# Moving the second-layer bias from a selector matmul to the evacuation add, with renumbered semaphore counts and finer waits in the late base build

A Trainium2 kernel in raw Bass, reviewed for correctness before it was run.

## The reference

~~~python
import numpy as np
import jax
import jax.numpy as jnp
def _softmax(x, axis=-1):
    return jax.nn.softmax(x, axis=axis)
def _gelu(x):
    return jax.nn.gelu(x, approximate=True)
def _silu(x):
    return jax.nn.silu(x)
def _sigmoid(x):
    return jax.nn.sigmoid(x)
def _layernorm(x, axis=-1, eps=1e-05):
    m = jnp.mean(x, axis=axis, keepdims=True)
    v = jnp.var(x, axis=axis, keepdims=True)
    return (x - m) / jnp.sqrt(v + eps)
def _scatter_add(tgt, idx, src, axis=0):
    return tgt.at[idx].add(src)
def _segment_sum(src, seg, n):
    return jax.ops.segment_sum(src, seg, n)
kernel_name = 'mk_cond_resid_d2_seqx_r2_cde14d'
def setup_inputs(seed: int=0):
    np.random.seed(seed)
    _w = jnp.asarray
    def _rec_inputs():
        import jax
        import jax.numpy as jnp
        _rk = jax.random.key(seed)
        x = -0.0002928 + 1 * jax.random.normal(jax.random.fold_in(_rk, 1), (8, 1024, 512), jnp.float32)
        _lenS = 1024 - jax.random.randint(jax.random.fold_in(_rk, 7), (8,), 0, max(1, 1024 // 4) + 1, jnp.int32)
        _lenS2 = 1024 - jax.random.randint(jax.random.fold_in(_rk, 8), (8,), 0, max(1, 1024 // 4) + 1, jnp.int32)
        cond_1024 = -0.00356592 + 0.997978 * jax.random.normal(jax.random.fold_in(_rk, 11), (8, 512), jnp.float32)
        return (x, cond_1024)
    x, cond_1024 = _rec_inputs()
    def _L0_cond_setup():
        import jax, jax.numpy as jnp
        import numpy as np
        B, T, D = (128, 32, 512)
        ADA, INTER, RANK = (512, 512, 8)
        LN_EPS = 1e-05
        def _layernorm(x, g, b):
            mu = jnp.mean(x, axis=-1, keepdims=True)
            var = jnp.var(x, axis=-1, keepdims=True)
            return (x - mu) * jax.lax.rsqrt(var + LN_EPS) * g + b
        key = jax.random.key(seed)
        ks = jax.random.split(key, 9)
        return {'x': jax.random.normal(ks[0], (B, T, D), dtype=jnp.float32), 'ada_emb': jax.random.normal(ks[1], (B, ADA), dtype=jnp.float32), 'base_layer': jax.random.normal(ks[2], (D, D), dtype=jnp.float32), 'w1': jax.random.normal(ks[3], (ADA, INTER), dtype=jnp.float32) * 0.02, 'b1': jnp.zeros((INTER,), dtype=jnp.float32), 'w2': jax.random.normal(ks[4], (INTER, 2 * D * RANK), dtype=jnp.float32) * 0.02, 'b2': jnp.zeros((2 * D * RANK,), dtype=jnp.float32), 'ln_g': jnp.ones((ADA,), dtype=jnp.float32), 'ln_b': jnp.zeros((ADA,), dtype=jnp.float32)}
    _L0_cond_all = _L0_cond_setup()
    _L0_cond_in = {k: v for k, v in _L0_cond_all.items() if k in ('base_layer', 'w1', 'b1', 'w2', 'b2', 'ln_g', 'ln_b')}
    del _L0_cond_all
    def _L1_cond_setup():
        import jax, jax.numpy as jnp
        import numpy as np
        IN_FEATURES = 512
        OUT_FEATURES = 512
        BATCH = 32
        SEQ = 512
        EPS = 1e-08
        key = jax.random.key(seed)
        k1, k2, k3 = jax.random.split(key, 3)
        Efou = jax.random.normal(k1, (BATCH, SEQ, IN_FEATURES), dtype=jnp.float32)
        y = jax.random.normal(k2, (BATCH, IN_FEATURES), dtype=jnp.float32)
        weight = jax.random.normal(k3, (IN_FEATURES, OUT_FEATURES), dtype=jnp.float32)
        return {'Efou': Efou, 'y': y, 'weight': weight}
    _L1_cond_all = _L1_cond_setup()
    _L1_cond_in = {k: v for k, v in _L1_cond_all.items() if k in ('weight',)}
    del _L1_cond_all
    return {'x': x, 'cond_1024': cond_1024, 'L0_cond_base_layer': _L0_cond_in['base_layer'], 'L0_cond_w1': _L0_cond_in['w1'], 'L0_cond_b1': _L0_cond_in['b1'], 'L0_cond_w2': _L0_cond_in['w2'], 'L0_cond_b2': _L0_cond_in['b2'], 'L0_cond_ln_g': _L0_cond_in['ln_g'], 'L0_cond_ln_b': _L0_cond_in['ln_b'], 'L1_cond_weight': _L1_cond_in['weight']}
def reference(x, cond_1024, L0_cond_base_layer, L0_cond_w1, L0_cond_b1, L0_cond_w2, L0_cond_b2, L0_cond_ln_g, L0_cond_ln_b, L1_cond_weight):
    import jax
    import jax.numpy as jnp
    def _L0_cond_ref(x, ada_emb, base_layer, w1, b1, w2, b2, ln_g, ln_b):
        import jax, jax.numpy as jnp
        import numpy as np
        B, T, D = (128, 32, 512)
        ADA, INTER, RANK = (512, 512, 8)
        LN_EPS = 1e-05
        def _layernorm(x, g, b):
            mu = jnp.mean(x, axis=-1, keepdims=True)
            var = jnp.var(x, axis=-1, keepdims=True)
            return (x - mu) * jax.lax.rsqrt(var + LN_EPS) * g + b
        b, t, d = x.shape
        ae = _layernorm(ada_emb, ln_g, ln_b)
        h = jax.nn.gelu(ae @ w1 + b1, approximate=False)
        xw = h @ w2 + b2
        x_a, x_b = jnp.split(xw, 2, axis=-1)
        x_a = x_a.reshape(b, d, RANK)
        x_b = x_b.reshape(b, d, RANK)
        layer = base_layer[None, :, :] + jnp.einsum('bdr,bkr->bdk', x_a, x_b)
        out = jnp.einsum('btc,bco->bto', x, layer)
        return x + out
    def _L1_cond_ref(Efou, y, weight):
        import jax, jax.numpy as jnp
        import numpy as np
        IN_FEATURES = 512
        OUT_FEATURES = 512
        BATCH = 32
        SEQ = 512
        EPS = 1e-08
        scale = 1.0 / np.sqrt(np.float32(weight.shape[0]))
        ys = y * scale
        d = jax.lax.rsqrt(jnp.einsum('bi,io->bo', ys * ys, weight * weight) + EPS)
        out = jnp.einsum('bsi,io->bso', Efou * ys[:, None, :], weight) * d[:, None, :]
        return out
    x = x + _L0_cond_ref(x, cond_1024, L0_cond_base_layer, L0_cond_w1, L0_cond_b1, L0_cond_w2, L0_cond_b2, L0_cond_ln_g, L0_cond_ln_b)
    x = x + _L1_cond_ref(x, cond_1024, L1_cond_weight)
    return x
_drawn_inputs = setup_inputs
def setup_inputs(seed=0):
    import zlib
    import numpy as np
    out = dict(_drawn_inputs(seed))
    spreads = {'L0_cond_b1': (0.0, 0.465),
     'L0_cond_b2': (0.0, 0.1),
     'L0_cond_ln_g': (1.0, 0.6),
     'L0_cond_ln_b': (0.0, 0.8)}
    factors = {}
    for name, (base, spread) in spreads.items():
        noise = np.random.default_rng([zlib.crc32(name.encode()), seed]).standard_normal(out[name].shape)
        drawn = base * np.exp(spread * noise) if base else spread * noise
        out[name] = jnp.asarray(drawn.astype(out[name].dtype))
    for name, factor in factors.items():
        out[name] = (out[name] * factor).astype(out[name].dtype)
    return out
~~~

## The kernel before

This version passed the check below.

Parts that the change does not touch are left out, as marked.

~~~python
from contextlib import ExitStack
import concourse.bass as bass
from concourse import mybir
ALU = mybir.AluOpType
ACT = mybir.ActivationFunctionType
F32 = mybir.dt.float32
F32R = mybir.dt.float32r
P = 128
B = 8
T = 1024
D = 512
RANK = 8
KC = D // P
HALVES = 2
TH = T // HALVES
UNITS = 16
STORED = 5
BANKS = 4
RTMP = 2
LN_EPS = 1e-5
D_EPS = 1e-8
YS_SCALE = float(D) ** -0.5
STREAMS = 5
PAIRS = 4
RAW = 6
X_RING = 4
Q_RING = 8
FAST = (1, 3, 5, 7)
STEPS = (("a11", "b11", 0, True), ("a12", "b21", 2, True), ("s2", "t2", 0, False), ("s3", "t3", 2, True),
         ("s1", "t1", 0, False), ("s4", "b22", 0, False), ("a22", "t4", 2, False))
X_QUARTER = {"b11": (0, 0), "b21": (0, 1), "b12": (1, 0), "b22": (1, 1)}
X_LAST = {(0, 0): "t1", (0, 1): "t4", (1, 0): "t3", (1, 1): "b22"}
X_HOME = {"b11": (0, 0), "b21": (0, 1), "b22": (1, 1), "t1": (0, 0), "t3": (1, 0), "t4": (0, 1), "t2": "sum"}
Q_HOME = {"a11": (0, 0), "a12": (0, 1), "a22": (1, 1), "s2": (0, 0), "s3": (1, 0), "s4": (0, 1), "s1": "sum"}
ORDER = (1, 2, 3, 4, 0, 5, 6, 7)
W2_AFTER = {(1, 0): 3, (1, 2): 3, (2, 0): 3, (2, 2): 3, (3, 0): 4}
def cond_residual_kernel(nc, xT, condp, w0T, w0n, w1n, wm, w2u, b2q, out):
    ctx = ExitStack()
    with ctx:
        def sb(name, shape, dt=F32):
            return ctx.enter_context(nc.sbuf_tensor(name, shape, dt))
        def sem(name):
            return ctx.enter_context(nc.semaphore(name))
        base = sb("base", [P, STORED, KC, D])
        w0s = sb("w0s", [P, 2, KC, D], F32R)
        qs = sb("qs", [P, Q_RING, 2, D], F32R)
# ... lines 47 to 55 left out
        ysb = sb("ysb", [P, KC, 64])
        dib = sb("dib", [P, KC, 64])
        ones = sb("ones", [P, P])
        ident = sb("ident", [P, P])
        eye4 = sb("eye4", [P, 4, 4])
        q_sum = sb("q_sum", [P, 2, 2 * P])
        mask = sb("mask", [P, 2, 4])
        cond_prm = sb("cond_prm", [P, KC * B + 3 * KC])
        ys = sb("ys", [P, B, KC])
        dts = sb("dts", [P, B, KC])
        dinv = sb("dinv", [P, B, KC])
        lns = sb("lns", [P, 16, KC * B])
        cond = cond_prm[:, 0:KC * B].rearrange("p (k b) -> p k b", k=KC)
        prm = cond_prm[:, KC * B:].rearrange("p (i k) -> p i k", i=3)
        wms, w1sq, w0raw = base[:, 2], base[:, 3], base[:, 4]
        ysq, ae = [base[:, 1, 2, i * P:(i + 1) * P].rearrange("p (k c) -> p k c", k=KC) for i in range(2)]
        d2_rows, h_rows = base[:, 1, 2, 2 * P:3 * P], base[:, 1, 2, 3 * P:4 * P]
        b2s = base[0:16, 1, 3, :]
        hz = base[:, 3, 0, :].rearrange("p (u k r b) -> p u k r b", u=4, k=KC, r=4)
        d_spread = base[:, 3, 3, :].rearrange("p (k n) -> p k n", k=KC)
        w0nat = base[:, 4]
        asp, csp = qs[:, 4, 0], qs[:, 4, 1]
        perm = qs[:, 5, 0].rearrange("p (o m) -> p o m", o=4)
        sel3 = ysb[:, 0:2].rearrange("p k (q b) -> p (k q) b", b=4)
        sel2 = dib[0:16, 0:2].rearrange("p k c -> p (k c)")
        pairs = stream[:, 0:2].rearrange("p s (q o) n -> p (s q) o n", q=2)
        raw = [xr[:, 0], xr[:, 1], stream[:, 2, 0:2], stream[:, 2, 2:4], stream[:, 3, 0:2], stream[:, 3, 2:4]]
        streams = [stream[:, i] for i in range(4)] + [xr[:].rearrange("p c k n -> p (c k) n")]
        ab, ct, c_part = stream[:, 0, 0], stream[0:64, 0, 1], stream[0:64, 0, 2]
        tiles = [ctx.enter_context(nc.psum_tensor(f"tile{i}", [P, D], F32)) for i in range(BANKS)]
        acc2 = ctx.enter_context(nc.psum_tensor("acc2", [P, D], F32))
        spare = ctx.enter_context(nc.psum_tensor("spare", [P, D], F32))
        aux = [ctx.enter_context(nc.psum_tensor(f"aux{i}", [P, D], F32)) for i in range(2)]
        ranks = [aux[0], aux[1], acc2, spare]
        cond_loaded = sem("cond_loaded")
        w1_loaded = [sem(f"w1_loaded{i}") for i in range(KC)]
        w0_loaded = [sem(f"w0_loaded{i}") for i in range(KC)]
        w0n_loaded = sem("w0n_loaded")
        wm_loaded = sem("wm_loaded")
        b2_loaded = sem("b2_loaded")
        w2_loaded = [sem(f"w2_loaded{i}") for i in range(STREAMS)]
        x_loaded = [sem(f"x_loaded{i}") for i in range(RAW)]
        stored = [sem(f"stored{i}") for i in range(PAIRS)]
        consts_ready = sem("consts_ready")
        pool_step = sem("pool_step")
        mask_ready = sem("mask_ready")
        ys_ready = sem("ys_ready")
# ... lines 103 to 124 left out
        hz_ready = sem("hz_ready")
        acc2_steps = sem("acc2_steps")
        r_used = sem("r_used")
        r_scaled = sem("r_scaled")
# ... lines 129 to 157 left out
        EARLY = STORED * KC
# ... lines 159 to 206 left out
        def q_raw(b, home):
            if home == "sum":
                return q_sum[:]
            i, j = home
            return base[:, (b - 1) % STORED, 2 * j:2 * j + 2, 2 * P * i:2 * P * i + 2 * P]
        def late_fast(b):
            return KC * len([f for f in FAST if STORED <= f <= b])
# ... lines 214 to 218 left out
            if b > STORED:
                engine.wait_ge(r_used, 3 * b)
            elif kc < KC - 1:
                engine.wait_ge(r_used, 3 * (b - 1) + kc + 1)
            else:
                engine.wait_ge(tile_done, b * KC)
        block = ctx.enter_context(nc.Block())
        @block.sync
        def _(sp):
            def load_w2(unit):
                at = unit % STREAMS
                if unit >= STREAMS:
                    sp.wait_ge(acc2_steps, 1 + unit - STREAMS + 1)
                sp.dma_start(streams[at], w2u[unit]).then_inc(w2_loaded[at], 16)
            def load_x(b, h, cp):
                r = raw_no[b, (h, cp)]
                if r >= RAW:
                    sp.wait_ge(x_lo, raw_used[r - RAW])
                else:
                    sp.wait_ge(acc2_steps, 1 + UNITS - 1)
                sp.dma_start(raw[r % RAW], xT[b, h, cp]).then_inc(x_loaded[r % RAW], 16)
            sp.dma_start(cond_prm[:], condp).then_inc(cond_loaded, 16)
            sp.dma_start(w1s[:, 0], w1n[:, 0]).then_inc(w1_loaded[0], 16)
            sp.dma_start(w1s[:, 1], w1n[:, 1]).then_inc(w1_loaded[1], 16)
            sp.dma_start(w0raw[:, 1], w0T[:, 1]).then_inc(w0_loaded[1], 16)
            for kc in range(2, KC):
                sp.dma_start(w1s[:, kc], w1n[:, kc]).then_inc(w1_loaded[kc], 16)
            for kc in range(2, KC):
                sp.dma_start(w0raw[:, kc], w0T[:, kc]).then_inc(w0_loaded[kc], 16)
            sp.dma_start(wms, wm).then_inc(wm_loaded, 16)
            sp.dma_start(b2s, b2q).then_inc(b2_loaded, 16)
            for unit in range(UNITS):
                load_w2(unit)
            sp.wait_ge(w0_lo, KC)
            sp.dma_start(w0nat, w0n).then_inc(w0n_loaded, 16)
            def store_block(b, name, slot):
                h, oh = int(name[2]) - 1, int(name[1]) - 1
                sp.wait_ge(block_out, dve_no[b, name, 1])
                sp.dma_start(out[b, h, oh], pairs[:, slot]).then_inc(stored[slot], 16)
            for b in range(B):
                load_x(b, 0, 0)
# ... lines 260 to 270 left out
            if B - 1 in FAST:
                store_block(B - 1, "c11", 0)
                store_block(B - 1, "c22", 2)
                for m in range(2):
                    sp.wait_ge(block_out, dve_no[B - 1, "c21", m])
                    sp.dma_start(out[B - 1, 0, 1, :, m:m + 1], pairs[:, 1, m:m + 1]).then_inc(stored[1], 16)
            for i in range(PAIRS):
                sp.wait_ge(stored[i], 16 * (B + (i == (1 if B - 1 in FAST else PAIRS - 1))))
        @block.gpsimd
        def _(pool):
            nc.gpsimd.memset(ones[:], 1.0).then_inc(pool_step, 1)
            nc.gpsimd.memset(base[:, 1, 2, 0:2 * P], 0.0).then_inc(pool_step, 1)
            nc.gpsimd.memset(sel3, 0.0).then_inc(pool_step, 1)
            nc.gpsimd.memset(eye4[:], 0.0).then_inc(pool_step, 1)
            pool.wait_ge(pool_step, 4)
            nc.gpsimd.affine_select(out=ident[:], in_=ones[:], compare_op=ALU.is_equal, fill=0.0, base=0,
                                    pattern=[[-1, P]], channel_multiplier=1).then_inc(consts_ready, 1)
            nc.gpsimd.affine_select(out=sel3, in_=sel3, compare_op=ALU.not_equal, fill=1.0, base=0,
                                    pattern=[[-4, 32], [-1, 4]], channel_multiplier=1).then_inc(consts_ready, 1)
            nc.gpsimd.affine_select(out=eye4[:], in_=eye4[:], compare_op=ALU.not_equal, fill=1.0, base=0,
                                    pattern=[[-1, 4], [1, 4]], channel_multiplier=0).then_inc(consts_ready, 1)
            nc.gpsimd.affine_select(out=sel2, in_=ones[0:16, :], compare_op=ALU.is_ge, fill=0.0, base=0,
                                    pattern=[[1, P]], channel_multiplier=-8).then_inc(pool_step, 1)
            pool.wait_ge(pool_step, 5)
            nc.gpsimd.affine_select(out=sel2, in_=sel2, compare_op=ALU.is_ge, fill=0.0, base=7,
                                    pattern=[[-1, P]], channel_multiplier=8).then_inc(consts_ready, 1)
            pool.wait_ge(consts_ready, 4)
            for c in range(2):
                for g in range(2):
                    for q in range(2):
                        src = ident[:, q * 64:(q + 1) * 64].rearrange("p (r b) -> p r b", b=B)[:, :, 4 * g:4 * g + 4]
                        dst = perm[:, 2 * c + g].rearrange("p (u v r b) -> p u v r b", u=2, v=2, b=4)
                        for i in range(2):
                            at = dst[:, q, i] if c else dst[:, i, q]
                            nc.gpsimd.tensor_copy(at, src).then_inc(perm_ready, 1)
            pool.wait_ge(mask_ready, 1)
            for b in range(B):
                if b < 4:
                    pool.wait_ge(squared, 1)
                else:
                    pool.wait_ge(squared, 2)
                if b == 2:
                    pool.wait_ge(tile_done, EARLY)
                elif b > 2:
                    pool.wait_ge(ac_done, keep(b - 2, KC - 1))
                nc.gpsimd.tensor_scalar(amk[:, b % 2], asq[:, b // 4].bitcast(F32), mask[:, 0, b % 4:b % 4 + 1], None,
                                        ALU.mult).then_inc(amk_ready, 1)
        @block.scalar
        def _(act):
            nc.scalar.dma_start(w0raw[:, 0], w0T[:, 0]).then_inc(w0_loaded[0], 16)
            act.wait_ge(pool_step, 1)
            nc.scalar.activation(lns[:, 15, 0:1], ones[:, 0:1], ACT.Sqrt)
            def w0_high(kc):
                act.wait_ge(w0_eyed, kc + 1)
# ... lines 325 to 329 left out
            def evacuate_base(b, chunks=range(KC)):
                for cc in chunks:
                    act.wait_ge(tile_done, b * KC + cc + 1)
                    nc.scalar.copy(base[:, b, cc, :], tiles[cc][:]).then_inc(bank_free, 1)
            def w1_square(kc):
                act.wait_ge(w1_loaded[kc], 16)
# ... lines 336 to 384 left out
            def q_high(b, q):
# ... lines 386 to 407 left out
                nc.scalar.copy(to, src).then_inc(p_hi, 1)
            act.wait_ge(ab_ready, 1)
            act.wait_ge(perm_ready, 16)
            nc.scalar.copy(asp[0:64, :], ab[64:128, :]).then_inc(a_hi, 1)
            nc.scalar.copy(asp[64:128, :], ab[64:128, :]).then_inc(a_hi, 1)
            evacuate_base(3)
            r_high(4, 3)
# ... lines 415 to 446 left out
            def plain_batch(b):
# ... lines 448 to 462 left out
                if n in FAST:
                    if late:
                        x_high(n, "b11")
                        x_high(n, "b21")
                        for cc in range(KC):
                            act.wait_ge(ac_done, keep(n, cc))
                            nc.scalar.copy(base[:, (n - 1) % STORED, cc], ranks[cc][:]).then_inc(late_kept, 1)
                    q_high(n, "a11")
                    q_high(n, "a12")
# ... lines 472 to 530 left out
        def _(dve):
# ... lines 532 to 556 left out
            dve.wait_ge(ys_ready, 1)
            dve.wait_ge(pool_step, 2)
            nc.vector.tensor_tensor(ysq[:, :, 0:B], ys[:].rearrange("p b k -> p k b"),
                                    ys[:].rearrange("p b k -> p k b"), ALU.mult).then_inc(ysq_ready, 1)
# ... lines 561 to 566 left out
            nc.vector.tensor_reduce(over_partitions(13), row(5).rearrange("p (k b) -> p b k", k=KC),
                                    mybir.AxisListType.X, ALU.add).then_inc(sum_done, 1)
            def add_two(kc):
                dve.wait_ge(w0_loaded[kc], 16)
                blk = w0raw[:, kc, kc * P:(kc + 1) * P]
                nc.vector.scalar_tensor_tensor(blk, ident[:], 2.0, blk, ALU.mult, ALU.add).then_inc(w0_eyed, 1)
            def w0_low(kc):
                dve.wait_ge(w0_hi, kc + 1)
                nc.vector.tensor_tensor(w0s[:, 1, kc], w0raw[:, kc], w0s[:, 0, kc].bitcast(F32),
                                        ALU.subtract).then_inc(w0_lo, 1)
            def r_scale(b, kc):
                n = b * KC + kc
                slot = rtmp[:, kc % RTMP]
                if n >= RTMP:
                    dve.wait_ge(r_lo, n + 1 - RTMP)
                scaled = nc.vector.tensor_scalar(slot, w1s[:, kc], ys[:, ORDER[b], kc:kc + 1], None, ALU.mult)
                if b == 0:
# ... lines 584 to 588 left out
                nc.vector.scalar_tensor_tensor(blk, ident[:], dinv[:, ORDER[b], kc:kc + 1], blk, ALU.mult,
                                               ALU.add).then_inc(r_eyed, 1)
            def r_low(b, kc):
                dve.wait_ge(r_hi, b * KC + kc + 1)
                nc.vector.tensor_tensor(rs[:, kc, 1], rtmp[:, kc % RTMP], rs[:, kc, 0].bitcast(F32),
                                        ALU.subtract).then_inc(r_lo, 1)
            def r_build(b):
                r_scale(b, 0)
# ... lines 597 to 602 left out
                r_low(b, 3)
            dve.wait_ge(consts_ready, 1)
            add_two(0)
            dve.wait_ge(w1_loaded[0], 16)
            r_scale(0, 0)
            dve.wait_ge(sum_done, 3)
            step(nc.vector.tensor_scalar(row(2, B), aux[0][:, 64:64 + B], 1.0 / D, LN_EPS, ALU.mult, ALU.add))
            w0_low(0)
            r_low(0, 0)
# ... lines 612 to 617 left out
            step(nc.vector.tensor_tensor(row(7, B), row(6, B), row(5, B), ALU.mult))
            step(nc.vector.scalar_tensor_tensor(row(0, B), row(7, B), 1.5, row(5, B), ALU.add, ALU.mult))
            w0_low(1)
            r_low(0, 1)
# ... lines 622 to 626 left out
            nc.vector.tensor_tensor(ae[:, :, 0:B], by_chunk(9), prm[:, 2].to_broadcast([P, KC, B]),
                                    ALU.add).then_inc(ae_ready, 1)
            w0_low(2)
            r_low(0, 2)
# ... lines 631 to 635 left out
            dve.wait_ge(d2_turned, 1)
            d_next(nc.vector.tensor_scalar(by_chunk(3), turned(1), D_EPS, None, ALU.add))
            dve.wait_ge(d_root, 1)
            d_next(nc.vector.reciprocal(row(6), row(4)))
            d_next(nc.vector.scalar_tensor_tensor(row(7), row(6), -0.5, row(3), ALU.mult, ALU.mult))
            d_next(nc.vector.tensor_tensor(row(8), row(7), row(6), ALU.mult))
            d_next(nc.vector.scalar_tensor_tensor(dts[:].rearrange("p b k -> p k b"), by_chunk(8), 1.5, by_chunk(6),
                                                  ALU.add, ALU.mult))
            d_next(nc.vector.tensor_tensor(dinv[:].rearrange("p b k -> p k b"),
                                           dts[:].rearrange("p b k -> p k b"), by_chunk(3), ALU.mult))
            r_scale(1, 0)
            r_scale(1, 1)
            r_low(1, 0)
            r_scale(1, 2)
            r_low(1, 1)
            dve.wait_ge(h_turned, 1)
            nc.vector.tensor_tensor(by_chunk(11), turned(2), prm[:, 0].to_broadcast([P, KC, B]),
                                    ALU.add).then_inc(z_ready, 1)
            dve.wait_ge(h_ready, 1)
            dve.wait_ge(consts_ready, 4)
            for u in range(4):
                nc.vector.tensor_tensor(hz[:, u], lns[:, 15].rearrange("p (k o b) -> p k o b", k=KC, o=1)
                                        .to_broadcast([P, KC, 4, B]),
                                        eye4[:, u].rearrange("p (o r c) -> p o r c", o=1, c=1)
                                        .to_broadcast([P, KC, 4, B]), ALU.mult).then_inc(hz_ready, 1)
            r_scale(1, 3)
            r_low(1, 2)
            r_low(1, 3)
            for kc in range(KC):
                nc.vector.tensor_scalar(d_spread[:, kc], ident[:], dinv[:, ORDER[0], kc:kc + 1], None,
                                        ALU.mult).then_inc(spread_ready, 1)
            nc.vector.tensor_reduce(mask[:, 0], sel3.rearrange("p q b -> p b q"), mybir.AxisListType.X,
                                    ALU.add).then_inc(mask_ready, 1)
            r_build(2)
            r_build(3)
# ... lines 671 to 676 left out
            def fix_first(cc):
                dve.wait_ge(w0n_loaded, 16)
                blk = w0nat[:, cc, cc * P:(cc + 1) * P]
                nc.vector.scalar_tensor_tensor(blk, ident[:], 2.0, blk, ALU.mult, ALU.add).then_inc(first_fixed, 1)
                dve.wait_ge(first_fixed, 3 * cc + 1)
                dve.wait_ge(spread_done, 1)
                nc.vector.tensor_tensor(w0nat[:, cc], spare[:], w0nat[:, cc], ALU.mult).then_inc(first_fixed, 1)
                dve.wait_ge(first_fixed, 3 * cc + 2)
                dve.wait_ge(bank_free, cc + 1)
                nc.vector.tensor_tensor(base[:, 0, cc], base[:, 0, cc], w0nat[:, cc], ALU.add).then_inc(first_fixed, 1)
            def x_low(b, x):
                home = X_HOME[x] if b in FAST else x
# ... lines 689 to 695 left out
                nc.vector.tensor_tensor(b11, b12, b11, ALU.subtract).then_inc(x_stepped, 1)
                dve.wait_ge(x_loaded[raw_no[b, (1, 1)] % RAW], 16 * raw_loads[b, (1, 1)])
                nc.vector.tensor_tensor(b12, b22, b12, ALU.subtract).then_inc(x_stepped, 1)
                dve.wait_ge(x_stepped, n + 1)
                nc.vector.tensor_tensor(t2, b22, b11, ALU.subtract).then_inc(x_stepped, 1)
                dve.wait_ge(x_stepped, n + 3)
                nc.vector.tensor_tensor(b21, b21, t2, ALU.subtract).then_inc(x_stepped, 1)
            def columns(to, by):
                return nc.vector.tensor_tensor(to[:].rearrange("p k (r b) -> p k r b", b=B),
                                               aux[0][:, 0:KC * 64].rearrange("p (k r b) -> p k r b", k=KC, b=B),
                                               by[:].rearrange("p b (k o) -> p k o b", o=1)
                                               .to_broadcast([P, KC, RANK, B]), ALU.mult)
            dve.wait_ge(acc2_steps, UNITS + 1)
            nc.vector.tensor_copy(ab, acc2[:]).then_inc(ab_ready, 1)
            r_low(4, 2)
            dve.wait_ge(a_hi, 2)
            nc.vector.tensor_tensor(asp[64:128, :], ab[64:128, :], asp[64:128, :].bitcast(F32),
                                    ALU.subtract).then_inc(a_lo, 1)
            dve.wait_ge(bt_done, 1)
            columns(ysb, ys).then_inc(cols_ready, 1)
            columns(dib, dinv).then_inc(cols_ready, 1)
            fix_first(0)
            r_low(4, 3)
            dve.wait_ge(c_halved, 1)
            nc.vector.tensor_tensor(ct, aux[1][0:64, :], c_part, ALU.add).then_inc(c_step, 1)
            dve.wait_ge(c_hi, 1)
            nc.vector.tensor_tensor(csp[64:128, :], ct, csp[0:64, :].bitcast(F32), ALU.subtract).then_inc(c_lo, 1)
# ... lines 723 to 725 left out
            def p_sum(b, cc):
# ... lines 727 to 729 left out
                dve.wait_ge(bank_free, keep(b, cc))
                nc.vector.tensor_tensor(base[:, b - 1, cc, :], ranks[cc][:], base[:, b - 1, cc, :],
                                        ALU.add).then_inc(p_summed, 1)
            def q_low(b, q):
                dve.wait_ge(p_hi, q_op[b, q] + 1)
# ... lines 735 to 738 left out
                else:
                    src = tiles[q][:] if b == 0 else base[:, b - 1, q, :] if b < STORED else ranks[q][:]
                nc.vector.tensor_tensor(to, src, hi, ALU.subtract).then_inc(p_lo, 1)
            def fast_operands(b):
# ... lines 743 to 746 left out
                else:
# ... lines 748 to 750 left out
                    dve.wait_ge(late_kept, late_fast(b))
                nc.vector.tensor_tensor(q_sum[:], a21, a22, ALU.add).then_inc(q_stepped, 1)
                nc.vector.tensor_tensor(a21, a11, a21, ALU.subtract).then_inc(q_stepped, 1)
                q_low(b, "a11")
                q_low(b, "a12")
                dve.wait_ge(q_stepped, n + 1)
                nc.vector.tensor_tensor(a11, q_sum[:], a11, ALU.subtract).then_inc(q_stepped, 1)
                dve.wait_ge(q_stepped, n + 3)
                nc.vector.tensor_tensor(a12, a12, a11, ALU.subtract).then_inc(q_stepped, 1)
# ... lines 760 to 765 left out
            def finish_block(b, name, j, part, slot, oh):
                for m in range(2):
# ... lines 768 to 771 left out
                    nc.vector.scalar_tensor_tensor(to, tiles[2 + m][:], dts[:, b, o:o + 1], to, ALU.mult,
                                                   ALU.add).then_inc(block_out, 1)
            for cc in range(KC):
                q_low(0, cc)
# ... lines 776 to 824 left out
            for b in range(B):
                if b in FAST:
                    fast_batch(b)
                else:
                    plain_batch(b)
        @block.tensor
        def _(pe):
            pe.wait_ge(pool_step, 1)
            def warm_up(n):
                for _ in range(n):
                    nc.tensor.matmul(tiles[BANKS - 1][:, 0:P], ones[:], ones[:], start=True, stop=True)
            def narrow(at, small, wide, ready=None):
                for kc in range(KC):
                    if ready:
                        pe.wait_ge(ready, kc + 1)
                    for g in range(KC):
                        last = nc.tensor.matmul(aux[1][32 * g:32 * g + 32, at * P:(at + 1) * P], small[:, kc],
                                                wide[:, kc, g * P:(g + 1) * P], start=kc == 0, stop=kc == KC - 1,
                                                skip_group_check=True)
                return last
            warm_up(6)
            pe.wait_ge(ln_step, 1)
            nc.tensor.matmul(aux[0][:, 0:B], ones[:], lns[:, 14, 0:B], start=True, stop=True).then_inc(sum_done, 1)
            warm_up(3)
            pe.wait_ge(sum_done, 2)
            nc.tensor.matmul(aux[0][:, 64:64 + B], ones[:], lns[:, 13, 0:B], start=True,
                             stop=True).then_inc(sum_done, 1)
            warm_up(4)
            units = [0]
            def w2_unit():
                u = units[0]
                units[0] += 1
                pe.wait_ge(hz_ready, u // 4 + 1)
                pe.wait_ge(w2_loaded[u % STREAMS], 16 * (u // STREAMS + 1))
                for g in range(4):
                    last = nc.tensor.matmul(acc2[32 * g:32 * g + 32, :], hz[:, u // 4, u % 4], streams[u % STREAMS][:, g, :],
                                            start=False, stop=True, skip_group_check=True)
                last.then_inc(acc2_steps, 1)
            def first_base(between):
                for kc in range(KC):
                    for u, v in ((0, 0), (1, 0), (0, 1)):
                        if (u, v) == (0, 0):
                            pe.wait_ge(w0_hi, kc + 1)
                            pe.wait_ge(r_hi, kc + 1)
                        elif v:
                            pe.wait_ge(r_lo, kc + 1)
                        else:
                            pe.wait_ge(w0_lo, kc + 1)
                        for cc in range(KC):
                            last = nc.tensor.matmul(tiles[cc][:], w0s[:, u, kc, cc * P:(cc + 1) * P], rs[:, kc, v],
                                                    start=kc == 0 and (u, v) == (0, 0),
                                                    stop=kc == KC - 1 and (u, v) == (0, 1))
# ... lines 877 to 881 left out
            def base_tiles(b, between):
                for kc in range(KC):
                    pe.wait_ge(r_lo, b * KC + kc + 1)
                    for cc in range(KC):
                        if kc == 0:
                            pe.wait_ge(bank_free, b * KC + cc + 1 - BANKS)
                        cols = slice(cc * P, (cc + 1) * P)
                        for u, v in ((0, 0), (0, 1), (1, 0)):
                            last = nc.tensor.matmul(tiles[cc][:], w0s[:, u, kc, cols], rs[:, kc, v],
                                                    start=kc == 0 and (u, v) == (0, 0),
                                                    stop=kc == KC - 1 and (u, v) == (1, 0))
# ... lines 893 to 897 left out
            def rank_free(b, cc):
# ... lines 899 to 902 left out
                elif b > 1:
                    pe.wait_ge(p_summed, keep(b - 1, cc))
                elif cc == KC - 1:
                    pe.wait_ge(first_fixed, 3 * KC)
            def rank_tile(b, cc, start=True):
                pe.wait_ge(amk_ready, b + 1)
                return nc.tensor.matmul((ranks[cc] if b else tiles[cc])[:], amk[:, b % 2, cc * P:(cc + 1) * P],
                                        csq[:, b // 4], start=start, stop=True)
            def rank(b, cc):
                rank_free(b, cc)
                rank_tile(b, cc).then_inc(ac_done, 1)
            def late_base(b, cc):
                if cc == 0:
                    pe.wait_ge(r_lo, b * KC + KC)
                rank_free(b, cc)
                cols = slice(cc * P, (cc + 1) * P)
                for kc in range(KC):
                    for u, v in ((0, 0), (0, 1), (1, 0)):
                        last = nc.tensor.matmul(ranks[cc][:], w0s[:, u, kc, cols], rs[:, kc, v],
                                                start=kc == 0 and (u, v) == (0, 0), stop=False)
                if cc == KC - 1:
                    last.then_inc(r_used, 3)
                rank_tile(b, cc, start=False).then_inc(ac_done, 1)
            def permute(bank, which, rows):
                nc.tensor.matmul(bank[:], perm[:, which], rows, start=True, stop=True).then_inc(perm_done, 1)
            def early(kc, u, v):
                if (kc, u, v) == (1, 0, 1):
                    pe.wait_ge(ysq_ready, 1)
                    narrow(0, ysq, w1sq, ready=w1sq_ready).then_inc(d2_done, 1)
                elif (kc, u, v) == (2, 0, 0):
                    pe.wait_ge(d2_copied, 1)
                    pe.wait_ge(consts_ready, 1)
                    nc.tensor.transpose(aux[0][:, P:2 * P], d2_rows, ident[:]).then_inc(d2_turned, 1)
                elif (kc, u, v) == (2, 0, 1):
                    pe.wait_ge(wm_loaded, 16)
                    pe.wait_ge(ae_ready, 1)
                    narrow(1, ae, wms).then_inc(h_done, 1)
                elif (kc, u, v) == (3, 1, 0):
                    pe.wait_ge(h_copied, 1)
                    nc.tensor.transpose(aux[0][:, 2 * P:3 * P], h_rows, ident[:]).then_inc(h_turned, 1)
            def with_w2(b, kc):
                if (b, kc) == (1, 0):
                    pe.wait_ge(b2_loaded, 16)
                    pe.wait_ge(consts_ready, 4)
                    nc.tensor.matmul(acc2[:], sel2, b2s, start=True, stop=True,
                                     skip_group_check=True).then_inc(acc2_steps, 1)
                elif (b, kc) == (1, 1):
                    pe.wait_ge(spread_ready, KC)
                    for c in range(KC):
                        last = nc.tensor.matmul(spare[:, c * P:(c + 1) * P], ones[:], d_spread[:, c], start=True,
                                                stop=True)
                    last.then_inc(spread_done, 1)
                for _ in range(W2_AFTER.get((b, kc), 0)):
                    w2_unit()
                if (b, kc) == (3, 3):
                    pe.wait_ge(ab_ready, 1)
                    for c in range(KC):
                        last = nc.tensor.transpose(aux[0][:, c * 64:(c + 1) * 64], ab[0:64, c * P:(c + 1) * P],
                                                   ident[0:64, 0:64])
                    last.then_inc(bt_done, 1)
# ... lines 963 to 965 left out
            def with_chain(kc):
                if kc == 0:
                    pe.wait_ge(cols_ready, 2)
                    for i in range(2):
                        for g in range(2):
                            c = 2 * g + i
                            nc.tensor.matmul(aux[1][64 * g:64 * g + 64, :], ysb[:, c], w1s[:, c], start=i == 0,
                                             stop=False, skip_group_check=True)
                    for i in range(2):
                        for g in range(2):
                            c = 2 * g + i
                            last = nc.tensor.matmul(aux[1][64 * g:64 * g + 64, c * P:(c + 1) * P], dib[:, c],
                                                    ident[:], start=False, stop=True, skip_group_check=True)
                    last.then_inc(c_done, 1)
                    pe.wait_ge(a_lo, 1)
                    permute(acc2, 0, asp)
                    permute(aux[0], 1, asp)
                elif kc == 1:
                    pe.wait_ge(c_lo, 1)
                    pe.wait_ge(squared, 2)
                    permute(acc2, 2, csp)
                    permute(aux[0], 3, csp)
            for kc in range(KC):
                pe.wait_ge(r_lo, 4 * KC + kc + 1)
                if kc == KC - 1:
                    pe.wait_ge(squared, 4)
                for cc in range(KC):
# ... lines 993 to 998 left out
                    if kc == KC - 1:
                        rank_tile(0, cc, start=False).then_inc(tile_done, 1)
                    elif cc == KC - 1:
                        last.then_inc(r_used, 1)
# ... lines 1003 to 1040 left out
            def fast_batch(b):
                n = b + 1
                for j, (q, x, bank, opens) in enumerate(STEPS):
                    pe.wait_ge(x_lo, x_op[b, x] + 1)
                    pe.wait_ge(p_lo, q_op[b, q] + 1)
                    for m in range(2):
# ... lines 1047 to 1052 left out
                        for k in range(2):
                            cols = slice(k * 2 * P + m * P, k * 2 * P + (m + 1) * P)
                            for u, v in ((0, 0), (0, 1), (1, 0)):
                                last = nc.tensor.matmul(tiles[bank + m][:], q_slot(b, q)[:, u, cols],
                                                        x_slot(b, x)[:, v, k],
                                                        start=opens and k == 0 and (u, v) == (0, 0),
                                                        stop=k == 1 and (u, v) == (1, 0), skip_group_check=True)
                        last.then_inc(tile_done, 1)
                    if STORED <= n < B and 1 <= j <= 4:
# ... lines 1062 to 1067 left out
def kernel(**inputs):
    import numpy as np
    import concourse.bacc as bacc
    from concourse.bass_utils import run_bass_kernel_spmd
    def chunked(a):
        return np.ascontiguousarray(a.reshape(KC, P, -1).transpose(1, 0, 2))
    def columns(a):
        return np.ascontiguousarray(a.reshape(KC, P).T)
    a = {k: np.asarray(v) for k, v in inputs.items()}
    x = a["x"].reshape(B, HALVES, TH, 2, 2, P)
    x = np.ascontiguousarray(x.transpose(0, 1, 3, 5, 4, 2))
    w2 = a["L0_cond_w2"].reshape(KC, P, 2, D, 2, 4)[:, :, ::-1]
    w2 = np.ascontiguousarray(w2.transpose(5, 0, 1, 2, 4, 3)).reshape(UNITS, P, 4, D)
    b2 = np.ascontiguousarray(a["L0_cond_b2"].reshape(2, D, RANK)[::-1].transpose(0, 2, 1)).reshape(16, D)
    arrays = {
        "xT": x,
        "condp": np.concatenate([chunked(a["cond_1024"].T).reshape(P, -1)]
                                + [columns(a["L0_cond_" + k]) for k in ("b1", "ln_g", "ln_b")], axis=1),
        "w0T": chunked(a["L0_cond_base_layer"].T),
        "w0n": chunked(a["L0_cond_base_layer"]),
        "w1n": chunked(a["L1_cond_weight"]),
        "wm": chunked(a["L0_cond_w1"]),
        "w2u": w2,
        "b2q": b2,
    }
    nc = bacc.Bacc("TRN2", target_bir_lowering=False, num_devices=1)
    aps = {k: nc.dram_tensor(f"in_{k}", v.shape, F32, kind="ExternalInput").ap() for k, v in arrays.items()}
    out = nc.dram_tensor("out", (B, HALVES, 2, P, 2, TH), F32, kind="ExternalOutput").ap()
    cond_residual_kernel(nc, out=out, **aps)
    r = run_bass_kernel_spmd(nc, [{f"in_{k}": v for k, v in arrays.items()}], core_ids=[0])
    return np.ascontiguousarray(r.results[0]["out"].transpose(0, 1, 5, 2, 4, 3)).reshape(B, T, D)
~~~

## The change

The bias of the second conditioning matrix no longer enters `acc2` through a 16-row selector matmul. The host repeats it to 128 rows, a DMA places it in the idle `q_sum` buffer, and the vector engine adds it while copying `acc2` to `ab`. This removes two Pool instructions, one full-width matmul and a PE wait on the bias load. `late_base` now waits for each K chunk of the scaled weight separately, so its first matmuls can start sooner, and two more warm-up matmuls keep the tensor engine busy.

~~~diff
--- before.py
+++ after.py
@@ -69,16 +69,15 @@
         prm = cond_prm[:, KC * B:].rearrange("p (i k) -> p i k", i=3)
         wms, w1sq, w0raw = base[:, 2], base[:, 3], base[:, 4]
         ysq, ae = [base[:, 1, 2, i * P:(i + 1) * P].rearrange("p (k c) -> p k c", k=KC) for i in range(2)]
         d2_rows, h_rows = base[:, 1, 2, 2 * P:3 * P], base[:, 1, 2, 3 * P:4 * P]
-        b2s = base[0:16, 1, 3, :]
         hz = base[:, 3, 0, :].rearrange("p (u k r b) -> p u k r b", u=4, k=KC, r=4)
         d_spread = base[:, 3, 3, :].rearrange("p (k n) -> p k n", k=KC)
         w0nat = base[:, 4]
         asp, csp = qs[:, 4, 0], qs[:, 4, 1]
         perm = qs[:, 5, 0].rearrange("p (o m) -> p o m", o=4)
+        b2s = q_sum[:].rearrange("p k n -> p (k n)")
         sel3 = ysb[:, 0:2].rearrange("p k (q b) -> p (k q) b", b=4)
-        sel2 = dib[0:16, 0:2].rearrange("p k c -> p (k c)")
         pairs = stream[:, 0:2].rearrange("p s (q o) n -> p (s q) o n", q=2)
         raw = [xr[:, 0], xr[:, 1], stream[:, 2, 0:2], stream[:, 2, 2:4], stream[:, 3, 0:2], stream[:, 3, 2:4]]
         streams = [stream[:, i] for i in range(4)] + [xr[:].rearrange("p c k n -> p (c k) n")]
         ab, ct, c_part = stream[:, 0, 0], stream[0:64, 0, 1], stream[0:64, 0, 2]
@@ -227,16 +226,16 @@
         def _(sp):
             def load_w2(unit):
                 at = unit % STREAMS
                 if unit >= STREAMS:
-                    sp.wait_ge(acc2_steps, 1 + unit - STREAMS + 1)
+                    sp.wait_ge(acc2_steps, unit - STREAMS + 1)
                 sp.dma_start(streams[at], w2u[unit]).then_inc(w2_loaded[at], 16)
             def load_x(b, h, cp):
                 r = raw_no[b, (h, cp)]
                 if r >= RAW:
                     sp.wait_ge(x_lo, raw_used[r - RAW])
                 else:
-                    sp.wait_ge(acc2_steps, 1 + UNITS - 1)
+                    sp.wait_ge(acc2_steps, UNITS - 1)
                 sp.dma_start(raw[r % RAW], xT[b, h, cp]).then_inc(x_loaded[r % RAW], 16)
             sp.dma_start(cond_prm[:], condp).then_inc(cond_loaded, 16)
             sp.dma_start(w1s[:, 0], w1n[:, 0]).then_inc(w1_loaded[0], 16)
             sp.dma_start(w1s[:, 1], w1n[:, 1]).then_inc(w1_loaded[1], 16)
@@ -288,14 +287,9 @@
             nc.gpsimd.affine_select(out=sel3, in_=sel3, compare_op=ALU.not_equal, fill=1.0, base=0,
                                     pattern=[[-4, 32], [-1, 4]], channel_multiplier=1).then_inc(consts_ready, 1)
             nc.gpsimd.affine_select(out=eye4[:], in_=eye4[:], compare_op=ALU.not_equal, fill=1.0, base=0,
                                     pattern=[[-1, 4], [1, 4]], channel_multiplier=0).then_inc(consts_ready, 1)
-            nc.gpsimd.affine_select(out=sel2, in_=ones[0:16, :], compare_op=ALU.is_ge, fill=0.0, base=0,
-                                    pattern=[[1, P]], channel_multiplier=-8).then_inc(pool_step, 1)
-            pool.wait_ge(pool_step, 5)
-            nc.gpsimd.affine_select(out=sel2, in_=sel2, compare_op=ALU.is_ge, fill=0.0, base=7,
-                                    pattern=[[-1, P]], channel_multiplier=8).then_inc(consts_ready, 1)
-            pool.wait_ge(consts_ready, 4)
+            pool.wait_ge(consts_ready, 3)
             for c in range(2):
                 for g in range(2):
                     for q in range(2):
                         src = ident[:, q * 64:(q + 1) * 64].rearrange("p (r b) -> p r b", b=B)[:, :, 4 * g:4 * g + 4]
@@ -651,9 +645,9 @@
             dve.wait_ge(h_turned, 1)
             nc.vector.tensor_tensor(by_chunk(11), turned(2), prm[:, 0].to_broadcast([P, KC, B]),
                                     ALU.add).then_inc(z_ready, 1)
             dve.wait_ge(h_ready, 1)
-            dve.wait_ge(consts_ready, 4)
+            dve.wait_ge(consts_ready, 3)
             for u in range(4):
                 nc.vector.tensor_tensor(hz[:, u], lns[:, 15].rearrange("p (k o b) -> p k o b", k=KC, o=1)
                                         .to_broadcast([P, KC, 4, B]),
                                         eye4[:, u].rearrange("p (o r c) -> p o r c", o=1, c=1)
@@ -704,10 +698,11 @@
                 return nc.vector.tensor_tensor(to[:].rearrange("p k (r b) -> p k r b", b=B),
                                                aux[0][:, 0:KC * 64].rearrange("p (k r b) -> p k r b", k=KC, b=B),
                                                by[:].rearrange("p b (k o) -> p k o b", o=1)
                                                .to_broadcast([P, KC, RANK, B]), ALU.mult)
-            dve.wait_ge(acc2_steps, UNITS + 1)
-            nc.vector.tensor_copy(ab, acc2[:]).then_inc(ab_ready, 1)
+            dve.wait_ge(b2_loaded, 16)
+            dve.wait_ge(acc2_steps, UNITS)
+            nc.vector.tensor_tensor(ab, acc2[:], b2s, ALU.add).then_inc(ab_ready, 1)
             r_low(4, 2)
             dve.wait_ge(a_hi, 2)
             nc.vector.tensor_tensor(asp[64:128, :], ab[64:128, :], asp[64:128, :].bitcast(F32),
                                     ALU.subtract).then_inc(a_lo, 1)
@@ -848,18 +843,18 @@
             warm_up(3)
             pe.wait_ge(sum_done, 2)
             nc.tensor.matmul(aux[0][:, 64:64 + B], ones[:], lns[:, 13, 0:B], start=True,
                              stop=True).then_inc(sum_done, 1)
-            warm_up(4)
+            warm_up(6)
             units = [0]
             def w2_unit():
                 u = units[0]
                 units[0] += 1
                 pe.wait_ge(hz_ready, u // 4 + 1)
                 pe.wait_ge(w2_loaded[u % STREAMS], 16 * (u // STREAMS + 1))
                 for g in range(4):
                     last = nc.tensor.matmul(acc2[32 * g:32 * g + 32, :], hz[:, u // 4, u % 4], streams[u % STREAMS][:, g, :],
-                                            start=False, stop=True, skip_group_check=True)
+                                            start=u == 0, stop=True, skip_group_check=True)
                 last.then_inc(acc2_steps, 1)
             def first_base(between):
                 for kc in range(KC):
                     for u, v in ((0, 0), (1, 0), (0, 1)):
@@ -911,13 +906,13 @@
             def rank(b, cc):
                 rank_free(b, cc)
                 rank_tile(b, cc).then_inc(ac_done, 1)
             def late_base(b, cc):
-                if cc == 0:
-                    pe.wait_ge(r_lo, b * KC + KC)
                 rank_free(b, cc)
                 cols = slice(cc * P, (cc + 1) * P)
                 for kc in range(KC):
+                    if cc == 0:
+                        pe.wait_ge(r_lo, b * KC + kc + 1)
                     for u, v in ((0, 0), (0, 1), (1, 0)):
                         last = nc.tensor.matmul(ranks[cc][:], w0s[:, u, kc, cols], rs[:, kc, v],
                                                 start=kc == 0 and (u, v) == (0, 0), stop=False)
                 if cc == KC - 1:
@@ -941,12 +936,9 @@
                     pe.wait_ge(h_copied, 1)
                     nc.tensor.transpose(aux[0][:, 2 * P:3 * P], h_rows, ident[:]).then_inc(h_turned, 1)
             def with_w2(b, kc):
                 if (b, kc) == (1, 0):
-                    pe.wait_ge(b2_loaded, 16)
-                    pe.wait_ge(consts_ready, 4)
-                    nc.tensor.matmul(acc2[:], sel2, b2s, start=True, stop=True,
-                                     skip_group_check=True).then_inc(acc2_steps, 1)
+                    pe.wait_ge(consts_ready, 3)
                 elif (b, kc) == (1, 1):
                     pe.wait_ge(spread_ready, KC)
                     for c in range(KC):
                         last = nc.tensor.matmul(spare[:, c * P:(c + 1) * P], ones[:], d_spread[:, c], start=True,
@@ -1077,9 +1069,10 @@
     x = a["x"].reshape(B, HALVES, TH, 2, 2, P)
     x = np.ascontiguousarray(x.transpose(0, 1, 3, 5, 4, 2))
     w2 = a["L0_cond_w2"].reshape(KC, P, 2, D, 2, 4)[:, :, ::-1]
     w2 = np.ascontiguousarray(w2.transpose(5, 0, 1, 2, 4, 3)).reshape(UNITS, P, 4, D)
-    b2 = np.ascontiguousarray(a["L0_cond_b2"].reshape(2, D, RANK)[::-1].transpose(0, 2, 1)).reshape(16, D)
+    b2 = a["L0_cond_b2"].reshape(2, D, RANK)[::-1].transpose(0, 2, 1).reshape(16, 1, D)
+    b2 = np.ascontiguousarray(np.broadcast_to(b2, (16, B, D))).reshape(P, D)
     arrays = {
         "xT": x,
         "condp": np.concatenate([chunked(a["cond_1024"].T).reshape(P, -1)]
                                 + [columns(a["L0_cond_" + k]) for k in ("b1", "ln_g", "ln_b")], axis=1),
~~~

## The check

The check is the build for the chip, then a run in the instruction-level simulator with its race detector on. The run must end, and the outputs must be finite and agree with the reference within bounds. The ways it can end:

A. it passes
B. a data race: two accesses to the same memory (SBUF, PSUM or DRAM) that nothing orders, a PSUM bank conflict among them
C. a semaphore race: a wait that different increments can meet, or an increment or clear that is not ordered with a wait and can change what the wait sees
D. deadlock or hang: instructions wait on each other for ever, whether the build finds the cycle, the simulator stops, or the run times out
E. NaN or inf turns up in an output or on the way
F. wrong values: finite, but they differ from the reference by more than the check allows
G. a read of memory that was never written or still holds another tile's data, or an access out of bounds
H. the build refuses the kernel: no space, an operand or instruction that the hardware rules do not allow, or a check of the builder such as low-precision accumulation
I. the chip stops the program with an error

## The review, before the run

**Opening `acc2`.** The selector matmul used to open the bank with `start=True`. Now `w2_unit` uses `start=u == 0`.
- Unit 0 issues four matmuls into `acc2[32 * g:32 * g + 32, :]`. Each has 32 output rows, which is one whole quadrant.
- The Trainium skill's PSUM page says a first matmul clears the bits of its bank over only the quadrants it writes. So g=1 does not clear what g=0 set.
- Units 1 to 15 add onto set bits. `narrow` already uses this pattern in `aux[1]`.
- Unit 0 writes all 128 partitions and 512 columns, so the DVE read meets no unwritten word.

**Bias layout.** An `acc2` row is p = 32g + 8r + b. With g = 2·half + rhi, p // 8 = 8·half + 4·rhi + rlo.
- The old selector gave row p the bias row p // 8.
- `np.broadcast_to(b2, (16, B, D))` reshaped to `(P, D)` gives the same row, with the same half reversal.
- The SBUF view is `[P, 512]`, matching `b2q` and `acc2`. The add has one PSUM and one SBUF input, both from partition 0, in fp32.

**`q_sum` reuse.** The DMA into `b2s` is issued early, and the visible code shows no earlier user of `q_sum`.
- DVE reads it after `dve.wait_ge(b2_loaded, 16)`.
- The next visible write is `nc.vector.tensor_tensor(q_sum[:], a21, a22, ALU.add)` in `fast_operands`, on the same engine and later in program order. Both are ordered: `dve.wait_ge(b2_loaded, 16)` covers the DMA, and `dve.wait_ge(a_hi, 2)`, whose increments ACT makes after waiting for `ab_ready`, covers the read.

**`acc2_steps`.** There are now 16 increments, one per unit.
- `W2_AFTER` gives 3+3+3+3+4 = 16 units.
- Unit 5 refills stream 0 after count 1, when unit 0 is done. Unit 15 waits for 11, when unit 10 is done.
- The first `load_x` group waits for 15. Streams 1 to 4 last held units 11 to 14, which are finished. Unit 15 sits in stream 0, which no raw slot uses.
- `ab` lies in stream 0, and DVE waits for 16, so unit 15 has been read. PE next writes `acc2` in `permute`, after `a_lo`, so there is no bank conflict.

**`consts_ready` and `pool_step`.** Three selects now increment `consts_ready`, and the visible waits are 1 and 3. The `pool_step` waits reach 4, with four memsets. `ident` is complete before the perm copies; `sel3` is complete before the mask reduction. `dib` has only its later use left. A leftover wait for 4 or 5 in an omitted line would hang, but every visible site was updated.

**`late_base`: least trust.** The old wait for all four chunks also held back the first write to `ranks[0]`, so it could have hidden a missing guard.
- `rank_free` still precedes every cc. The visible branch for b=5 waits on `p_summed` for batch 4, whose `p_sum` reads that bank. The branches for b=6 and b=7 are omitted. They must cover the `late_kept` copies of batch 5 and the `p_lo` reads of batch 6.
- For data, `r_low` waits for `r_hi` before incrementing `r_lo`, so count `b * KC + kc + 1` covers both halves of `rs[:, kc]`, provided the late chunks are built in order. `base_tiles` uses the same wait.
- After cc=0 all four counts have been met, so cc=1..3 need none.
- `r_used` still rises by 3 only at the last cc, after every read of `rs`.
- No new cycle arises, since the same waits had to be met before cc=0 could finish.

**Small items.** The extra warm-ups write `tiles[3]`, which nothing reads before `first_base` reopens it. Removing the PE wait on `b2_loaded` loses nothing, because PE no longer touches the bias and `base[0:16, 1, 3]` is no longer borrowed. The fp32 bias add should not hurt accuracy.

Chances: A 88%, B 4%, C 1%, D 3%, E 0.5%, F 2%, G 0.5%, H 1%, I 0%.
Forecast: A

## The result

The version passed the check.

## An earlier try

An earlier version of this change was refused by the build:

~~~text
AssertionError: Cannot rearrange SBTensorHandle or PSumTensorHandle across different partitions
  line 1089, in kernel: cond_residual_kernel(nc, out=out, **aps)
  line 225, in cond_residual_kernel: @block.sync
  line 248, in _: sp.dma_start(q_sum[:].rearrange("(k b) h n -> k b (h n)", b=B),
~~~

From that version to this one:

~~~diff
--- before.py
+++ after.py
@@ -239,20 +239,19 @@
             sp.dma_start(cond_prm[:], condp).then_inc(cond_loaded, 16)
             sp.dma_start(w1s[:, 0], w1n[:, 0]).then_inc(w1_loaded[0], 16)
             sp.dma_start(w1s[:, 1], w1n[:, 1]).then_inc(w1_loaded[1], 16)
             sp.dma_start(w0raw[:, 1], w0T[:, 1]).then_inc(w0_loaded[1], 16)
             for kc in range(2, KC):
                 sp.dma_start(w1s[:, kc], w1n[:, kc]).then_inc(w1_loaded[kc], 16)
             for kc in range(2, KC):
                 sp.dma_start(w0raw[:, kc], w0T[:, kc]).then_inc(w0_loaded[kc], 16)
             sp.dma_start(wms, wm).then_inc(wm_loaded, 16)
-            sp.dma_start(q_sum[:].rearrange("(k b) h n -> k b (h n)", b=B),
-                         b2q.rearrange("k (o n) -> k o n", o=1).to_broadcast([16, B, D])).then_inc(b2_loaded, 16)
+            sp.dma_start(b2s, b2q).then_inc(b2_loaded, 16)
             for unit in range(UNITS):
                 load_w2(unit)
             sp.wait_ge(w0_lo, KC)
             sp.dma_start(w0nat, w0n).then_inc(w0n_loaded, 16)
             def store_block(b, name, slot):
                 h, oh = int(name[2]) - 1, int(name[1]) - 1
                 sp.wait_ge(block_out, dve_no[b, name, 1])
                 sp.dma_start(out[b, h, oh], pairs[:, slot]).then_inc(stored[slot], 16)
             for b in range(B):
@@ -1065,19 +1064,20 @@
     def chunked(a):
         return np.ascontiguousarray(a.reshape(KC, P, -1).transpose(1, 0, 2))
     def columns(a):
         return np.ascontiguousarray(a.reshape(KC, P).T)
     a = {k: np.asarray(v) for k, v in inputs.items()}
     x = a["x"].reshape(B, HALVES, TH, 2, 2, P)
     x = np.ascontiguousarray(x.transpose(0, 1, 3, 5, 4, 2))
     w2 = a["L0_cond_w2"].reshape(KC, P, 2, D, 2, 4)[:, :, ::-1]
     w2 = np.ascontiguousarray(w2.transpose(5, 0, 1, 2, 4, 3)).reshape(UNITS, P, 4, D)
-    b2 = np.ascontiguousarray(a["L0_cond_b2"].reshape(2, D, RANK)[::-1].transpose(0, 2, 1)).reshape(16, D)
+    b2 = a["L0_cond_b2"].reshape(2, D, RANK)[::-1].transpose(0, 2, 1).reshape(16, 1, D)
+    b2 = np.ascontiguousarray(np.broadcast_to(b2, (16, B, D))).reshape(P, D)
     arrays = {
         "xT": x,
         "condp": np.concatenate([chunked(a["cond_1024"].T).reshape(P, -1)]
                                 + [columns(a["L0_cond_" + k]) for k in ("b1", "ln_g", "ln_b")], axis=1),
         "w0T": chunked(a["L0_cond_base_layer"].T),
         "w0n": chunked(a["L0_cond_base_layer"]),
         "w1n": chunked(a["L1_cond_weight"]),
         "wm": chunked(a["L0_cond_w1"]),
         "w2u": w2,
~~~

## Which parts matter

Each of these was run through the same check:

- the change without its part at lines 708 to 852 (from `dve.wait_ge(acc2_steps, UNITS + 1)`) of the kernel before: deadlocked ("DeadlockException: Deadlock detected! / simulate(): machine quiescent with 21 timeline(s) still parked — deadlock: /   core 0 I-104: parked on SemWait { wait: SyncWait { sync_type: semaphore, id: 182, ant_name: Some("x_lo"), wait_mode: sem_ge_imm, wait_value: Some(1), wait_reg: None }, receive_overhead_ns: 0 }")

## Why

**The renumbered `acc2_steps`.** Before the change the selector matmul and the 16 calls of `w2_unit` gave 17 increments. The new code has 16, because `W2_AFTER` sums to 3+3+3+3+4.

The vector engine now has `dve.wait_ge(acc2_steps, UNITS)`. One run decides this place. With lines 708 to 852 put back, the wait for `UNITS + 1`, the plain `tensor_copy` and `warm_up(4)` return, and the simulator deadlocks. A count that stops at 16 can never meet 17.

The message names only one of 21 parked timelines, a wait for `x_lo` to reach 1. In code order the vector engine's wait stands in its main sequence after the definition of `x_low`, and its batch loop comes later. Waiters for `x_lo` include the SP engine in `load_x` and the tensor engine in `fast_batch`. The SP engine would be waiting for work that the vector engine reaches only after its own stuck wait. That link is read from the code; the message does not print the vector engine's wait.

**The stream refills.** Unit 5 waits for count 1, so unit 0 has read stream 0. The first x loads wait for 15, and units 11 to 14, the last in streams 1 to 4, are done by then. Unit 15 lies in stream 0, which no `raw` slot uses. Leaving the old `1 +` here would only have delayed the loads. Going one lower would have let a DMA overwrite a stream still being read. Neither is run.

**Opening the bank.** `start=u == 0` is set on all four matmuls of unit 0, one per 32-row quadrant. The Trainium skill's "PSUM — Partial Sum Buffer" says an opening matmul clears the bits of its bank only over the quadrants it writes, so the four do not disturb each other. Opening only `g == 0` would have left unit 0 adding or overwriting in the other three quadrants as their old bits dictated; this is not run.

**The bias.** Row p of `acc2` needs bias row p // 8, and `np.broadcast_to(b2, (16, B, D))` reshaped to `(P, D)` gives it. Repeating the 16 rows as a block, in order p % 16, would give finite wrong values (not run).

The data lands in `q_sum`, and `dve.wait_ge(b2_loaded, 16)` precedes the read. The later visible write of `q_sum` in `fast_operands` comes after `dve.wait_ge(a_hi, 2)`, whose increments ACT makes after waiting for the add's `ab_ready`, and the race detector found no conflict.

The earlier try shows how the repeat could not be written. It viewed `q_sum` as `(k b) h n -> k b (h n)`, which splits the partition axis, and the build refused it. Repeating the rows on the host keeps the partitions in one leading dimension.

**`consts_ready`.** Three selects increment it, and the visible waits are 1 and 3. A leftover 4 would never be met; this was not run.

**`late_base`.** Each chunk has `pe.wait_ge(r_lo, b * KC + kc + 1)` during `cc == 0`, and the later `cc` values need no new wait. `rank_free` is still called before the first write to each bank. Part of `rank_free` is left out, so the passing run, not the visible text, vouches for those branches.

The runs do not separate the `late_base` change, the warm-up count or the `consts_ready` edits from the rest, and none shows a gain in time.

## On a chip

Nothing shown ran on a chip. The quadrant-wise opening of `acc2` rests on the skill's PSUM page, which reports it as measured on trn2; whether the two extra warm-up matmuls and the finer waits save time is not shown by anything above.

## The review in hindsight

The forecast was right. The deciding step was counting `acc2_steps` again: "There are now 16 increments, one per unit", checked against `W2_AFTER` and each wait. The run with the old wait of 17 put back confirms that this count carries the change.

The quadrant argument for `start=u == 0` and the p // 8 row mapping were worked out from the code and agree with the pass.

The review gave its least trust to `late_base` because the old wait could have hidden a missing guard and branches of `rank_free` are left out. That was a fair limit to state, and the pass shows that those branches hold in the simulator.

One small gap is that the review did not say that the vector engine's wait was the one site where a stale `+ 1` is fatal, while the stale `1 +` on the SP engine would only have been slower.

## What to carry to other kernels

When a producer is removed from a semaphore, recount the increments and revisit every wait on it: a wait left one too high for the final count hangs, as the run with the old wait of 17 showed. When an accumulation loses its opening matmul, check that the new first matmuls open every quadrant the accumulation writes, and that no other group is still accumulating in those quadrants of the bank. Do not split the partition axis of an on-chip tensor in a view: the build refused it here, and the skill's "DMA: Bandwidth & Descriptors" warns that an SBUF-side DMA pattern stepping whole partitions in a later dimension mis-addresses, exempting only a destination walked through a DGE shape register.
